# A change to a kernel

A Trainium2 kernel in raw Bass. Each change is traced through the code before it is run; then its result is given, and at the end why.

## The inputs

From the reference program:

~~~python
kernel_name = 'mk_gnn_resnorm_d1_gnn_r8_da2d11'
~~~

The reference program's inputs, by name, type and shape:

~~~text
x: float32 [6250, 128]
src: int32 [100000]
dst: int32 [100000]
L0_gnn_W_msg_1: float32 [128, 128]
L0_gnn_b_msg_1: float32 [128]
L0_gnn_W_msg_2: float32 [128, 128]
L0_gnn_b_msg_2: float32 [128]
L0_gnn_W_msg_3: float32 [128, 128]
L0_gnn_b_msg_3: float32 [128]
L0_gnn_W_att_1: float32 [256, 1]
L0_gnn_b_att_1: float32 [1]
L0_gnn_W_att_2: float32 [256, 1]
L0_gnn_b_att_2: float32 [1]
L0_gnn_W_att_3: float32 [256, 1]
L0_gnn_b_att_3: float32 [1]
L0_gnn_W_c1: float32 [256, 128]
L0_gnn_b_c1: float32 [128]
L0_gnn_W_c2: float32 [128, 128]
L0_gnn_b_c2: float32 [128]
~~~

## The kernel

This version passes the check below. Parts that the changes do not touch are left out, as marked.

~~~python
import concourse.bass as bass
import concourse.mybir as mybir
from contextlib import ExitStack
P = 128
HEADS = 3
WIN = 48
TILES = 2
GROUP = TILES * P
ROW = P + HEADS
CHUNK = 4
COLS = CHUNK * P
DONE = float(1 << 20)
FLT_MAX = 3.4028234663852886e38
EPS = 1e-5
RING = 8
N_EXP = 3
N_WT = 4
N_SUM = 3
N_QW = 2
REGS = 16
def gnn_program(nc, x, src, dst, w_msg, b_msg, w_att, b_att, w_c1, b_c1, w_c2, b_c2, table, out):
    f32, bf16, i32 = mybir.dt.float32, mybir.dt.bfloat16, mybir.dt.int32
    ALU, ACT, AX = mybir.AluOpType, mybir.ActivationFunctionType, mybir.AxisListType.X
    n_nodes = x.shape[0]
    n_edges = src.shape[0]
    n_blocks = -(-n_nodes // P)
    n_cols = n_blocks * P
    n_pad = -(-max(n_cols, n_nodes + WIN) // 32) * 32
    n_chunks = -(-n_blocks // CHUNK)
    n_groups = -(-n_edges // GROUP)
    n_rows = -(-n_groups // P)
    full_groups = n_edges // GROUP
    tail_edges = n_edges - full_groups * GROUP
    def blocks_of(c):
        return min(CHUNK, n_blocks - c * CHUNK)
    def nodes_of(c):
        return min(COLS, n_nodes - c * COLS)
    def block_nodes(i):
        return min(P, n_nodes - i * P)
    def tile_edges(g, h):
        return min(P, n_edges - g * GROUP - h * P)
    ctx = ExitStack()
    with ctx:
        def sb(name, shape, dt=f32):
            return ctx.enter_context(nc.sbuf_tensor(name, shape, dt))
        def sem(name):
            return ctx.enter_context(nc.semaphore(name))
        x_rows = sb("x_rows", [P, n_blocks, P])
        x_t = sb("x_t", [P, n_cols])
        acc = sb("acc", [P, HEADS + 1, n_pad])
        split = sb("split", [3 * HEADS, n_pad], bf16)
# ... lines 52 to 54 left out
        wc1 = sb("wc1", [P, 2, P])
# ... lines 56 to 63 left out
        ident = sb("ident", [P, P])
        ident_bf = sb("ident_bf", [P, P], bf16)
        pick = sb("pick", [3 * HEADS, HEADS, P], bf16)
# ... lines 67 to 71 left out
        eps_col = sb("eps_col", [P, 1])
# ... lines 73 to 82 left out
        WORK = 5400
        work = sb("work", [P, WORK])
        def area(at, *dims):
            n = 1
            for d in dims:
                n *= d
            view = work[:, at:at + n]
            if len(dims) == 2:
                view = view.rearrange("p (a b) -> p a b", a=dims[0])
            if len(dims) == 3:
                view = view.rearrange("p (a b c) -> p a b c", a=dims[0], b=dims[1])
            if len(dims) == 4:
                view = view.rearrange("p (a b c d) -> p a b c d", a=dims[0], b=dims[1], c=dims[2])
            return view, at + n
        bank = [ctx.enter_context(nc.psum_tensor(f"bank{i}", [P, 512], f32)) for i in range(8)]
        def bank_bf(i):
            return bank[i][:, :].bitcast(bf16)
        h1, at = area(0, 2, COLS)
        h2, at = area(at, 2, COLS)
        msg, at = area(at, 2, CHUNK, P)
        rows, at = area(at, 2, CHUNK, ROW)
        src_f, at = area(at, n_rows, GROUP)
# ... lines 105 to 133 left out
        SPLIT_STEPS = 5
        def split_parts(dve, chain, blocks):
            value = per_node[:, blocks, 0:HEADS]
            for j in range(3):
                part = parts[:, blocks, j * HEADS:(j + 1) * HEADS]
                chain(dve.tensor_copy(part, value))
                if j < 2:
                    chain(dve.tensor_tensor(part_rest[:, blocks, :], value, part, ALU.subtract))
                    value = part_rest[:, blocks, :]
        def transpose_parts(pe, to, blocks):
            for i in blocks:
                at = (i - blocks[0]) * P
                last = pe.transpose(to[0:3 * HEADS, at:at + P], parts[:, i, :], ident_bf[:, :])
            return last
        def chained(eng, s):
            count = [0]
            def chain(instruction):
                count[0] += 1
                instruction.then_inc(s, 1)
                eng.wait_ge(s, count[0])
                return count[0]
            return chain
        def column(v):
            return v.rearrange("(p o) -> p o", o=1)
        with nc.Block() as block:
            @block.sync
            def _(sp):
                for c in range(n_chunks):
                    n = nodes_of(c)
                    if n == COLS:
                        to = x_rows[:, c * CHUNK:(c + 1) * CHUNK, :]
                        of = x[c * COLS:(c + 1) * COLS, :].rearrange("(i p) f -> p i f", p=P)
                    else:
                        assert n <= P
                        to, of = x_rows[0:n, c * CHUNK, :], x[c * COLS:n_nodes, :]
                    sp.dma_start(to, of).then_inc(s_x[c], 16)
                sp.wait_ge(s_idz, 2)
                for j, ids in enumerate((src, dst)):
                    r, done = 0, 0
                    for r in range(full_groups // P):
                        sp.dma_start(ids_i[:, j, r, :],
                                      ids[r * P * GROUP:(r + 1) * P * GROUP].rearrange("(p e) -> p e", e=GROUP)
                                      ).then_inc(s_ids, 16)
                        done = (r + 1) * P
                    left = full_groups - done
                    if left:
                        sp.dma_start(ids_i[0:left, j, done // P, :],
                                      ids[done * GROUP:full_groups * GROUP].rearrange("(p e) -> p e", e=GROUP)
                                      ).then_inc(s_ids, 16)
                    if tail_edges:
                        p, r = full_groups % P, full_groups // P
                        sp.dma_start(ids_i[p:p + 1, j, r, 0:tail_edges],
                                      ids[full_groups * GROUP:n_edges].rearrange("(p e) -> p e", p=1)
                                      ).then_inc(s_ids, 16)
                for to, of in ((bc1[:, :], column(b_c1)), (bc2_all[:, :], b_c2.partition_broadcast(P)),
                               (wc1[:, :, :], w_c1.rearrange("(h p) f -> p h f", p=P)), (wc2[:, :], w_c2)):
                    sp.dma_start(to, of).then_inc(s_wu, 16)
                for c in range(n_chunks):
                    n = nodes_of(c)
                    sp.wait_ge(s_row, c + 1)
                    if n == COLS:
                        to = table[c * COLS:(c + 1) * COLS, :].rearrange("(i p) f -> p i f", p=P)
                        of = rows[:, c % 2, :, :]
                    else:
                        to, of = table[c * COLS:n_nodes, :], rows[0:n, c % 2, 0, :]
                    sp.dma_start(to, of).then_inc(s_tab[c % 2], 16)
                for j in range(2):
                    sp.wait_ge(s_tab[j], 16 * len(range(j, n_chunks, 2)))
            @block.scalar
            def _(act):
                for to, of, s in ((w1, w_msg[0], s_wb[0]), (b1, column(b_msg[0]), s_wb[0]),
                                  (w2, w_msg[1], s_wb[1]), (b2, column(b_msg[1]), s_wb[1]),
                                  (w3, w_msg[2], s_wb[2]), (b3_all, b_msg[2].partition_broadcast(P), s_wb[2])):
                    act.dma_start(to[:, :], of).then_inc(s, 16)
                act.wait_ge(s_wb[0], 32)
                for c in range(n_chunks + 4):
                    if c < n_chunks:
                        n = nodes_of(c)
                        act.wait_ge(s_tr, c + 1)
                        act.copy(x_t[:, c * COLS:c * COLS + n], bank[T_BANK][:, 0:n]).then_inc(s_xt, 1)
                    if 1 <= c <= n_chunks:
                        n = nodes_of(c - 1)
                        act.wait_ge(s_l1, c)
                        if c >= 3:
                            act.wait_ge(s_l2, c - 2)
                        act.activation(h1[:, (c - 1) % 2, 0:n], bank[L1_BANK][:, 0:n], ACT.Relu,
                                       bias=b1[:, 0:1]).then_inc(s_h1, 1)
                    if c >= 4:
                        d, n = c - 4, blocks_of(c - 4) * P
                        act.wait_ge(s_pt, d + 1)
                        act.copy(split[:, d * COLS:d * COLS + n],
                                 bank_bf(PARTS_BANK)[0:3 * HEADS, 0:n]).then_inc(s_pc, 1)
            @block.vector
            def _(dve):
                chain = chained(dve, s_cdve)
                dve.memset(eps_col[:, :], EPS)
                dve.memset(split[:, n_cols:n_pad], 0.0)
                dve.memset(x_t[:, n_nodes:n_cols], 0.0)
                chain(dve.memset(per_node[:, :, :], 0.0))
                dve.wait_ge(s_const, 6)
                chain(dve.tensor_copy(ident_bf[:, :], ident[:, :]))
                chain(dve.tensor_copy(columns[:, :], columns_i[:, :]))
                dve.wait_ge(s_wb[1], 32)
                split_chain = chained(dve, s_split)
                for c in range(n_chunks + 1):
                    if c < n_chunks:
                        n = nodes_of(c)
                        dve.wait_ge(s_l2, c + 1)
                        if c >= 2:
                            dve.wait_ge(s_l3, c - 1)
                        dve.tensor_scalar(h2[:, c % 2, 0:n], bank[L2_BANK][:, 0:n], b2[:, 0:1], 0.0,
                                          ALU.add, ALU.max).then_inc(s_h2, 1)
                    if c == 0:
                        dve.wait_ge(s_wb[2], 32)
                        dve.wait_ge(s_wl, 16 * 3 * HEADS)
                        dve.wait_ge(s_wu, 64)
                    if c >= 1:
# ... lines 251 to 259 left out
                        dve.tensor_tensor(per_node[0:m, mine, 0:HEADS], logits[:, :, HEADS:2 * HEADS],
                                          b_logit[0:m, :].unsqueeze(1).to_broadcast([m, nb, HEADS]),
                                          ALU.add).then_inc(s_pq, 1)
                        dve.tensor_tensor(msg[0:m, d % 2, 0:nb, :],
                                          bank[L3_BANK + d % 2][0:m, 0:nb * P].rearrange(
                                              "p (i f) -> p i f", f=P),
                                          b3_all[0:m, :].unsqueeze(1).to_broadcast([m, nb, P]),
                                          ALU.add).then_inc(s_msg, 1)
                        dve.wait_ge(s_tr, d + 1)
                        here = x_rows[0:m, mine, :]
# ... lines 270 to 282 left out
            @block.gpsimd
            def _(pool):
                pool.memset(ids_i[:, 0, :, :], 0).then_inc(s_idz, 1)
                pool.memset(ids_i[:, 1, :, :], int(DONE)).then_inc(s_idz, 1)
                pool.memset(ident[:, :], 0.0).then_inc(s_const, 1)
                pool.memset(pick[:, :, :], 0.0).then_inc(s_const, 1)
                pool.iota(columns_i[:, :], pattern=[[1, WIN]], base=0,
                          channel_multiplier=0).then_inc(s_const, 1)
                pool.wait_ge(s_const, 3)
                pool.affine_select(out=ident[:, :], in_=ident[:, :], compare_op=ALU.not_equal, fill=1.0,
                                   base=0, pattern=[[-1, P]], channel_multiplier=1).then_inc(s_const, 1)
                for part in range(3):
                    pool.affine_select(out=pick[:, :, :], in_=pick[:, :, :], compare_op=ALU.not_equal,
                                       fill=1.0, base=-HEADS * part, pattern=[[-1, HEADS], [0, P]],
                                       channel_multiplier=1).then_inc(s_const, 1)
                    pool.wait_ge(s_const, 5 + part)
                for k in range(HEADS):
                    for h in range(2):
                        pool.dma_start(w_logit[:, h * HEADS + k:h * HEADS + k + 1],
                                       w_att[k][h * P:(h + 1) * P, :]).then_inc(s_wl, 16)
                    pool.dma_start(b_logit[:, k:k + 1], b_att[k].partition_broadcast(P)).then_inc(s_wl, 16)
                step = -(-HEADS * n_pad // n_chunks)
                acc_flat = acc[:, 0:HEADS, :].rearrange("p k n -> p (k n)")
                pool.memset(acc[:, HEADS, n_ids:n_pad], 0.0)
                for c in range(n_chunks):
                    pool.memset(acc_flat[:, c * step:min((c + 1) * step, HEADS * n_pad)], 0.0)
                    nb, m = blocks_of(c), min(nodes_of(c), P)
                    pool.wait_ge(s_msg, c + 1)
                    pool.tensor_scalar_max(rows[0:m, c % 2, 0:nb, 0:P], msg[0:m, c % 2, 0:nb, :],
                                           0.0).then_inc(s_row, 1)
                    if c == n_chunks // 2 + 1:
                        pool.wait_ge(s_idf, 1)
                        pool.memset(acc[:, HEADS, 0:n_ids], 0.0)
            @block.tensor
            def _(pe):
                pe.wait_ge(s_const, 4)
                for s in range(n_chunks + 4):
                    if s < n_chunks:
                        c = s
                        pe.wait_ge(s_x[c], 16)
                        if c >= 1:
                            pe.wait_ge(s_xt, c)
                        for i in range(blocks_of(c)):
                            m = block_nodes(c * CHUNK + i)
                            last = pe.transpose(bank[T_BANK][:, i * P:i * P + m],
                                                x_rows[0:m, c * CHUNK + i, :], ident[0:m, 0:m])
                        last.then_inc(s_tr, 1)
                    if 0 <= s - 1 < n_chunks:
                        c, n = s - 1, nodes_of(s - 1)
                        if c == 0:
                            pe.wait_ge(s_wb[0], 32)
                        pe.wait_ge(s_xt, c + 1)
                        if c >= 1:
                            pe.wait_ge(s_h1, c)
                        pe.matmul(bank[L1_BANK][:, 0:n], w1[:, :], x_t[:, c * COLS:c * COLS + n],
                                  start=True, stop=True).then_inc(s_l1, 1)
                    if 0 <= s - 2 < n_chunks:
                        c, n = s - 2, nodes_of(s - 2)
                        if c == 0:
                            pe.wait_ge(s_wb[1], 32)
                        pe.wait_ge(s_h1, c + 1)
                        if c >= 1:
                            pe.wait_ge(s_h2, c)
                        pe.matmul(bank[L2_BANK][:, 0:n], w2[:, :], h1[:, c % 2, 0:n],
                                  start=True, stop=True).then_inc(s_l2, 1)
                    if 0 <= s - 4 < n_chunks:
                        c = s - 4
                        if c == 0:
                            pe.wait_ge(s_cdve, 2)
                        pe.wait_ge(s_split, SPLIT_STEPS * (c + 1))
                        if c >= 1:
                            pe.wait_ge(s_pc, c)
                        transpose_parts(pe, bank_bf(PARTS_BANK),
                                        range(c * CHUNK, c * CHUNK + blocks_of(c))).then_inc(s_pt, 1)
                    if 0 <= s - 3 < n_chunks:
                        c = s - 3
# ... lines 359 to 364 left out
                        if c >= 2:
                            pe.wait_ge(s_msg, c - 1)
                        for i in range(blocks_of(c)):
                            b = c * CHUNK + i
                            m = block_nodes(b)
                            pe.matmul(bank[L3_BANK + c % 2][0:m, i * P:(i + 1) * P],
# ... lines 371 to 384 left out
        gath, at = area(0, RING * TILES, ROW)
# ... lines 386 to 388 left out
        expo, at = area(at, N_EXP, HEADS + 1, TILES * WIN)
        mask, at = area(at, N_EXP, TILES, WIN)
        wt, at = area(at, N_WT, HEADS + 1, TILES * WIN)
        a_sum, at = area(at, N_WT, TILES, HEADS + 1)
        assert at <= WORK
        s_first = sem("s_first")
        s_prep = sem("s_prep")
        s_ptr = sem("s_ptr")
        s_gath = [sem(f"s_gath{j}") for j in range(RING * TILES)]
# ... lines 398 to 405 left out
        s_last = sem("s_last")
        more_reg = nc.alloc_registers("more")
        nc.br("pass_start")
        with nc.body("pass_start", valid_engines=mybir.ALL_ENGINES):
            with nc.Block() as block:
                def window_registers(eng):
                    regs = {}
                    def window(g):
                        if g % REGS == 0:
                            n = min(REGS, n_groups - g)
                            fresh = [eng.alloc_register(f"win{g + j}") for j in range(n)]
                            eng.load(fresh, win_row[0:1, g:g + n])
                            for j in range(n):
                                regs[g + j] = eng.snap(fresh[j], donate=True, min_val=0, max_val=n_nodes)
                        return regs.pop(g)
                    return window
                @block.gpsimd
                def _(pool):
                    for g in range(n_groups):
                        if g >= RING:
                            pool.wait_ge(s_sum, g - RING + 1)
                        for h in range(TILES):
                            m = tile_edges(g, h)
                            slot = (g % RING) * TILES + h
                            pool.indirect_dma_start(
                                out=gath[0:m, slot, :], out_offset=None, in_=table[:, :],
                                in_offset=bass.IndirectOffsetOnAxis(ap=src_t[0:m, h, g:g + 1], axis=0),
                            ).then_inc(s_gath[slot], 16)
                def rows_landed(eng, g, h):
                    eng.wait_ge(s_gath[(g % RING) * TILES + h], 16 * (g // RING + 1))
                @block.tensor
                def _(pe):
                    pe.wait_ge(s_prep, 3)
                    for h in range(TILES):
                        for r in range(n_rows):
                            last = pe.transpose(bank[h][:, r * P:(r + 1) * P],
                                                dist[:, r, h * P:(h + 1) * P], ident[:, :])
                    last.then_inc(s_ptr, 1)
                    for r in range(n_rows):
                        pe.transpose(bank[2][0:1, r * P:(r + 1) * P], win_col[:, r:r + 1], ident[:, :])
                    pe.wait_ge(s_prep, 6)
                    pe.transpose(bank[3][0:1, 0:P], least[:, :], ident[:, :]).then_inc(s_ptr, 1)
                    pe.wait_ge(s_prep, 9)
                    window = window_registers(pe)
                    def q_window(g):
                        start = window(g)
                        if g >= N_QW:
                            pe.wait_ge(s_exp, g - N_QW + 1)
                        for k in range(HEADS):
                            last = pe.matmul(bank[g % N_QW][:, k * WIN:(k + 1) * WIN], pick[:, k, :],
                                             split[:, bass.ds(start, WIN)], start=True, stop=True)
                        last.then_inc(s_qw, 1)
                    for g in range(N_QW):
                        q_window(g)
                    pe.wait_ge(s_fill, 1)
                    for g in range(n_groups):
                        sums = bank[N_QW + g % N_SUM]
                        tiles = [h for h in range(TILES) if tile_edges(g, h) > 0]
                        pe.wait_ge(s_wt, g + 1)
                        if g >= N_SUM:
                            pe.wait_ge(s_acc, g - N_SUM + 1)
                        for h in tiles:
                            m = tile_edges(g, h)
                            rows_landed(pe, g, h)
                            pe.matmul(sums[:, 0:HEADS * WIN],
                                      gath[0:m, (g % RING) * TILES + h, 0:P],
                                      wt[0:m, g % N_WT, 0:HEADS, h * WIN:(h + 1) * WIN],
                                      start=h == tiles[0], stop=h == tiles[-1])
                        pe.wait_ge(s_as, g + 1)
                        for h in tiles:
                            m = tile_edges(g, h)
                            last = pe.matmul(sums[0:HEADS + 1, HEADS * WIN:(HEADS + 1) * WIN],
                                             a_sum[0:m, g % N_WT, h, :],
                                             wt[0:m, g % N_WT, HEADS, h * WIN:(h + 1) * WIN],
                                             start=h == tiles[0], stop=h == tiles[-1])
                        last.then_inc(s_sum, 1)
                        if g + N_QW < n_groups:
                            q_window(g + N_QW)
                @block.scalar
                def _(act):
                    for g in range(n_groups):
                        act.wait_ge(s_qw, g + 1)
                        if g >= N_EXP:
                            act.wait_ge(s_wt, g - N_EXP + 1)
                        for h in range(TILES):
                            m = tile_edges(g, h)
                            rows_landed(act, g, h)
                            slot = (g % RING) * TILES + h
                            for k in range(HEADS):
                                last = act.activation(expo[0:m, g % N_EXP, k, h * WIN:(h + 1) * WIN],
                                                      bank[g % N_QW][0:m, k * WIN:(k + 1) * WIN], ACT.Exp,
                                                      bias=gath[0:m, slot, P + k:P + k + 1])
                        last.then_inc(s_exp, 1)
                @block.vector
                def _(dve):
# ... lines 501 to 526 left out
                    def masks(g):
                        if g >= N_EXP:
                            dve.wait_ge(s_wt, g - N_EXP + 1)
                        for h in range(TILES):
                            last = dve.tensor_scalar(mask[:, g % N_EXP, h, :], columns[:, :],
                                                     dst_t[:, h, g:g + 1], FLT_MAX, ALU.is_equal, ALU.mult)
                        last.then_inc(s_mask, 1)
                    def add_sums(g):
                        start = window(g)
                        dve.wait_ge(s_sum, g + 1)
                        if g >= 1:
                            dve.wait_ge(s_acc, g)
                        here = acc[:, :, bass.ds(start, WIN)]
                        dve.tensor_tensor(here, here,
                                          bank[N_QW + g % N_SUM][:, 0:(HEADS + 1) * WIN].rearrange(
                                              "p (k w) -> p k w", w=WIN), ALU.add).then_inc(s_acc, 1)
                    masks(0)
                    for g in range(n_groups):
# ... lines 545 to 551 left out
                        dve.scalar_tensor_tensor(wt[:, g % N_WT, :, :], expo[:, g % N_EXP, :, :], 1.0,
                                                 both.unsqueeze(1).to_broadcast([P, HEADS + 1, TILES * WIN]),
                                                 ALU.max, ALU.min).then_inc(s_wt, 1)
                        if g >= 1:
                            add_sums(g - 1)
                        dve.wait_ge(s_wt, g + 1)
                        dve.tensor_reduce(
                            a_sum[:, g % N_WT, :, 0:HEADS].rearrange("p h k -> p k h"),
                            wt[:, g % N_WT, 0:HEADS, :].rearrange("p k (h w) -> p k h w", h=TILES),
                            AX, ALU.add).then_inc(s_as, 1)
                    add_sums(n_groups - 1)
            nc.regs_load(more_reg, more[0:1, 0:1])
            nc.all_engine_barrier(sems_to_clear=range(s_first.num, s_last.num + 1))
            nc.br_cmp(more_reg, 0, on_true="pass_end", on_false="pass_start", comp_op="IS_EQ",
                      engines=mybir.ALL_ENGINES)
        nc.switch_bb("pass_end")
        hidden, at = area(0, 2, COLS)
        y, at = area(at, 3, CHUNK, P)
        res, at = area(at, 3, CHUNK, P)
        stats, at = area(at, 2, CHUNK, 6)
        moments, at = area(at, 2, CHUNK, 2)
        deviation, at = area(at, 2, CHUNK)
        assert at <= WORK
        s_at = sem("s_at")
        s_d3 = sem("s_d3")
        s_pt3 = sem("s_pt3")
        s_pc3 = sem("s_pc3")
        s_bs = sem("s_bs")
        s_sc = sem("s_sc")
        s_01 = sem("s_01")
        s_u1 = sem("s_u1")
        s_hid = sem("s_hid")
        s_u2 = sem("s_u2")
        s_y = sem("s_y")
        s_chain = sem("s_chain")
        s_var = sem("s_var")
        s_dev = sem("s_dev")
        s_res = sem("s_res")
        s_out = [sem(f"s_out{j}") for j in range(3)]
        SCALE_STEPS = 3 + SPLIT_STEPS
        BANK_BLOCKS = 8
        scale_blocks = [range(i, min(i + BANK_BLOCKS, n_blocks)) for i in range(0, n_blocks, BANK_BLOCKS)]
        n_part_banks = len(scale_blocks)
        with nc.Block() as block:
            @block.tensor
            def _(pe):
                for i in range(n_blocks):
                    last = pe.transpose(bank[7][:, i * 4:(i + 1) * 4], acc[0:4, HEADS, i * P:(i + 1) * P],
                                        ident[0:4, 0:4])
                last.then_inc(s_at, 1)
                for b, blocks in enumerate(scale_blocks):
                    pe.wait_ge(s_d3, SCALE_STEPS * (1 if b == 0 else 2))
                    transpose_parts(pe, bank_bf(b), blocks).then_inc(s_pt3, 1)
                pe.wait_ge(s_pc3, n_part_banks)
                def broadcast(c):
                    if c >= 1:
                        pe.wait_ge(s_sc, c)
                    n = nodes_of(c)
                    for k in range(HEADS):
                        last = pe.matmul(bank[k][:, 0:n], pick[:, k, :], split[:, c * COLS:c * COLS + n],
                                         start=True, stop=True)
                    last.then_inc(s_bs, 1)
                def second(c):
                    pe.wait_ge(s_hid, c + 1)
                    if c >= 2:
                        pe.wait_ge(s_y, c - 1)
                    for i in range(blocks_of(c)):
                        m = block_nodes(c * CHUNK + i)
                        last = pe.matmul(bank[5 + c % 2][0:m, i * P:(i + 1) * P],
                                         hidden[:, c % 2, i * P:i * P + m], wc2[:, :], start=True, stop=True)
                    last.then_inc(s_u2, 1)
                broadcast(0)
                for c in range(n_chunks):
                    n = nodes_of(c)
                    cols = slice(c * COLS, c * COLS + n)
                    if c >= 2:
                        pe.wait_ge(s_hid, c - 1)
                    pe.matmul(bank[3 + c % 2][:, 0:n], wc1[:, 0, :], x_t[:, cols], start=True, stop=False)
                    if c + 1 < n_chunks:
                        broadcast(c + 1)
                    pe.wait_ge(s_sc, c + 1)
                    pe.matmul(bank[3 + c % 2][:, 0:n], wc1[:, 1, :], acc[:, 2, cols], start=False, stop=False)
                    pe.wait_ge(s_01, c + 1)
                    pe.matmul(bank[3 + c % 2][:, 0:n], wc1[:, 1, :], acc[:, 0, cols],
                              start=False, stop=True).then_inc(s_u1, 1)
                    if c >= 1:
                        second(c - 1)
                second(n_chunks - 1)
            @block.gpsimd
            def _(pool):
                for c in range(n_chunks):
                    cols = slice(c * COLS, c * COLS + nodes_of(c))
                    pool.wait_ge(s_sc, c + 1)
                    pool.tensor_tensor(acc[:, 0, cols], acc[:, 0, cols], acc[:, 1, cols],
                                       ALU.add).then_inc(s_01, 1)
            @block.scalar
            def _(act):
                for b, blocks in enumerate(scale_blocks):
                    act.wait_ge(s_pt3, b + 1)
                    act.copy(split[:, blocks[0] * P:(blocks[-1] + 1) * P],
                             bank_bf(b)[0:3 * HEADS, 0:len(blocks) * P]).then_inc(s_pc3, 1)
                def deviations(c):
                    m, nb = min(nodes_of(c), P), blocks_of(c)
                    act.wait_ge(s_var, c + 1)
                    act.activation(deviation[0:m, c % 2, 0:nb], moments[0:m, c % 2, 0:nb, 1], ACT.Sqrt,
                                   bias=eps_col[0:m, 0:1]).then_inc(s_dev, 1)
                for c in range(n_chunks):
                    n = nodes_of(c)
                    act.wait_ge(s_u1, c + 1)
                    if c >= 2:
                        act.wait_ge(s_u2, c - 1)
                    act.activation(hidden[:, c % 2, 0:n], bank[3 + c % 2][:, 0:n], ACT.Relu,
                                   bias=bc1[:, 0:1]).then_inc(s_hid, 1)
                    if c >= 1:
                        deviations(c - 1)
                deviations(n_chunks - 1)
            @block.vector
            def _(dve):
                chain = chained(dve, s_d3)
                dve.wait_ge(s_at, 1)
                for blocks in (slice(0, BANK_BLOCKS), slice(BANK_BLOCKS, n_blocks)):
                    some = per_node[:, blocks, :]
                    n = blocks.stop - blocks.start
                    chain(dve.tensor_scalar_max(some, bank[7][:, blocks.start * 4:blocks.stop * 4].rearrange(
                        "p (i j) -> p i j", j=4), 1.0))
                    chain(dve.reciprocal(some, some))
                    chain(dve.scalar_tensor_tensor(
                        some[:, :, 0:HEADS], some[:, :, 0:HEADS], 1.0 / HEADS,
                        some[:, :, HEADS:HEADS + 1].to_broadcast([P, n, HEADS]), ALU.mult, ALU.mult))
                    split_parts(dve, chain, blocks)
                chain = chained(dve, s_chain)
                def scale(c):
                    cols = slice(c * COLS, c * COLS + nodes_of(c))
                    dve.wait_ge(s_bs, c + 1)
                    for k in range(HEADS):
                        last = dve.tensor_tensor(acc[:, k, cols], acc[:, k, cols],
                                                 bank[k][:, 0:nodes_of(c)], ALU.mult)
                    last.then_inc(s_sc, 1)
                def moments_of(c):
                    m, nb = min(nodes_of(c), P), blocks_of(c)
                    dve.wait_ge(s_u2, c + 1)
                    if c >= 3:
                        dve.wait_ge(s_res, c - 2)
                    dve.tensor_tensor(y[0:m, c % 3, 0:nb, :],
                                      bank[5 + c % 2][0:m, 0:nb * P].rearrange("p (i f) -> p i f", f=P),
                                      x_rows[0:m, c * CHUNK:c * CHUNK + nb, :], ALU.add).then_inc(s_y, 1)
                    dve.wait_ge(s_y, c + 1)
                    for i in range(nb):
                        last = dve.bn_stats(stats[0:m, c % 2, i, :], y[0:m, c % 3, i, :])
                    chain(last)
                    for i in range(nb):
                        last = dve.bn_aggr(moments[0:m, c % 2, i, :], stats[0:m, c % 2, i, :])
                    last.then_inc(s_var, 1)
                def normalise(c):
                    m, nb = min(nodes_of(c), P), blocks_of(c)
                    dve.wait_ge(s_dev, c + 1)
                    chain(dve.reciprocal(deviation[0:m, c % 2, 0:nb], deviation[0:m, c % 2, 0:nb]))
                    if c >= 3:
                        dve.wait_ge(s_out[c % 3], 16 * (c // 3))
                    for i in range(nb):
                        last = dve.tensor_scalar(res[0:m, c % 3, i, :], y[0:m, c % 3, i, :],
                                                 moments[0:m, c % 2, i, 0:1], deviation[0:m, c % 2, i:i + 1],
                                                 ALU.subtract, ALU.mult)
                    last.then_inc(s_res, 1)
                scale(0)
                for c in range(n_chunks + 2):
                    if c + 1 < n_chunks:
                        scale(c + 1)
                    if 0 <= c - 1 < n_chunks:
                        moments_of(c - 1)
                    if 0 <= c - 2 < n_chunks:
                        normalise(c - 2)
            @block.sync
            def _(sp):
                for c in range(n_chunks):
                    n = nodes_of(c)
                    sp.wait_ge(s_res, c + 1)
                    if n == COLS:
                        to = out[c * COLS:(c + 1) * COLS, :].rearrange("(i p) f -> p i f", p=P)
                        of = res[:, c % 3, :, :]
                    else:
                        to, of = out[c * COLS:n_nodes, :], res[0:n, c % 3, 0, :]
                    sp.dma_start(to, of).then_inc(s_out[c % 3], 16)
                for j in range(3):
                    sp.wait_ge(s_out[j], 16 * len(range(j, n_chunks, 3)))
_INS = ["x", "src", "dst",
        "L0_gnn_W_msg_1", "L0_gnn_W_msg_2", "L0_gnn_W_msg_3", "L0_gnn_b_msg_1", "L0_gnn_b_msg_2", "L0_gnn_b_msg_3",
        "L0_gnn_W_att_1", "L0_gnn_W_att_2", "L0_gnn_W_att_3", "L0_gnn_b_att_1", "L0_gnn_b_att_2", "L0_gnn_b_att_3",
        "L0_gnn_W_c1", "L0_gnn_b_c1", "L0_gnn_W_c2", "L0_gnn_b_c2"]
def kernel(**inputs):
# ... lines 742 to 746 left out
    for name in _INS:
        v = np.ascontiguousarray(inputs[name])
        arrays[f"in_{name}"] = v
        a[name.replace("L0_gnn_", "")] = nc.dram_tensor(
            f"in_{name}", v.shape, mybir.dt.from_np(v.dtype), kind="ExternalInput").ap()
    n, d = inputs["x"].shape
    table = nc.dram_tensor("message_table", (n, ROW), mybir.dt.float32, kind="Internal").ap()
    out = nc.dram_tensor("out", (n, d), mybir.dt.float32, kind="ExternalOutput").ap()
# ... lines 755 to 760 left out
~~~

## The check

Each version is built for the chip and then run in the instruction-level simulator with its race detector on. The run must end, and the outputs must be finite and agree with the reference within bounds. A version can fail by a data race, a semaphore race, a deadlock, NaN or inf, wrong values, a read of memory that it has not written, or a refusal by the build. The simulator fills memory that was never written with NaN and refuses most reads of bytes that still belong to an earlier tile.

## Change 1, to the kernel above

~~~diff
--- before.py
+++ after.py
@@ -206,7 +206,7 @@
                                   (w3, w_msg[2], s_wb[2]), (b3_all, b_msg[2].partition_broadcast(P), s_wb[2])):
                     act.dma_start(to[:, :], of).then_inc(s, 16)
                 act.wait_ge(s_wb[0], 32)
-                for c in range(n_chunks + 4):
+                for c in range(n_chunks + 5):
                     if c < n_chunks:
                         n = nodes_of(c)
                         act.wait_ge(s_tr, c + 1)
@@ -218,8 +218,8 @@
                             act.wait_ge(s_l2, c - 2)
                         act.activation(h1[:, (c - 1) % 2, 0:n], bank[L1_BANK][:, 0:n], ACT.Relu,
                                        bias=b1[:, 0:1]).then_inc(s_h1, 1)
-                    if c >= 4:
-                        d, n = c - 4, blocks_of(c - 4) * P
+                    if c >= 5:
+                        d, n = c - 5, blocks_of(c - 5) * P
                         act.wait_ge(s_pt, d + 1)
                         act.copy(split[:, d * COLS:d * COLS + n],
                                  bank_bf(PARTS_BANK)[0:3 * HEADS, 0:n]).then_inc(s_pc, 1)
@@ -316,7 +316,7 @@
             @block.tensor
             def _(pe):
                 pe.wait_ge(s_const, 4)
-                for s in range(n_chunks + 4):
+                for s in range(n_chunks + 5):
                     if s < n_chunks:
                         c = s
                         pe.wait_ge(s_x[c], 16)
@@ -345,8 +345,8 @@
                             pe.wait_ge(s_h2, c)
                         pe.matmul(bank[L2_BANK][:, 0:n], w2[:, :], h1[:, c % 2, 0:n],
                                   start=True, stop=True).then_inc(s_l2, 1)
-                    if 0 <= s - 4 < n_chunks:
-                        c = s - 4
+                    if 0 <= s - 5 < n_chunks:
+                        c = s - 5
                         if c == 0:
                             pe.wait_ge(s_cdve, 2)
                         pe.wait_ge(s_split, SPLIT_STEPS * (c + 1))
@@ -431,6 +431,10 @@
                                 out=gath[0:m, slot, :], out_offset=None, in_=table[:, :],
                                 in_offset=bass.IndirectOffsetOnAxis(ap=src_t[0:m, h, g:g + 1], axis=0),
                             ).then_inc(s_gath[slot], 16)
+                    for j in range(RING * TILES):
+                        pool.wait_ge(s_gath[j], 16 * sum(
+                            (g % RING) * TILES + h == j for g in range(n_groups) for h in range(TILES)
+                            if tile_edges(g, h) > 0))
                 def rows_landed(eng, g, h):
                     eng.wait_ge(s_gath[(g % RING) * TILES + h], 16 * (g // RING + 1))
                 @block.tensor
@@ -561,79 +565,113 @@
                             AX, ALU.add).then_inc(s_as, 1)
                     add_sums(n_groups - 1)
             nc.regs_load(more_reg, more[0:1, 0:1])
+            nc.br_cmp(more_reg, 0, on_true="pass_end", on_false="pass_again", comp_op="IS_EQ",
+                      engines=mybir.ALL_ENGINES)
+        with nc.body("pass_again", valid_engines=mybir.ALL_ENGINES):
+            nc.gpsimd.dma_reset(range(s_first.num, s_last.num + 1))
             nc.all_engine_barrier(sems_to_clear=range(s_first.num, s_last.num + 1))
-            nc.br_cmp(more_reg, 0, on_true="pass_end", on_false="pass_start", comp_op="IS_EQ",
-                      engines=mybir.ALL_ENGINES)
+            nc.br("pass_start")
         nc.switch_bb("pass_end")
         hidden, at = area(0, 2, COLS)
         y, at = area(at, 3, CHUNK, P)
         res, at = area(at, 3, CHUNK, P)
-        stats, at = area(at, 2, CHUNK, 6)
-        moments, at = area(at, 2, CHUNK, 2)
-        deviation, at = area(at, 2, CHUNK)
+        square, at = area(at, CHUNK, P)
+        total, at = area(at, 3, CHUNK)
+        less_mean, at = area(at, 3, CHUNK)
+        spread, at = area(at, 3, CHUNK)
+        deviation, at = area(at, 3, CHUNK)
+        shift, at = area(at, 3, CHUNK)
         assert at <= WORK
+        BANK_BLOCKS = 8
+        SCALE_STEPS = 3 + SPLIT_STEPS
+        stretches = [range(0, CHUNK), range(CHUNK, CHUNK + BANK_BLOCKS), range(CHUNK + BANK_BLOCKS, n_blocks)]
+        loads = [(n, stretch[i:i + BANK_BLOCKS]) for n, stretch in enumerate(stretches)
+                 for i in range(0, len(stretch), BANK_BLOCKS)]
+        HEAD_BANKS, U1_BANKS, U2_BANKS = (0, 1, 2), (3, 4), (5, 6)
+        SUMS_BANKS, LOAD_BANKS = (7, U1_BANKS[1], 7), U2_BANKS
         s_at = sem("s_at")
         s_d3 = sem("s_d3")
         s_pt3 = sem("s_pt3")
         s_pc3 = sem("s_pc3")
         s_bs = sem("s_bs")
         s_sc = sem("s_sc")
-        s_01 = sem("s_01")
+        s_hs = sem("s_hs")
         s_u1 = sem("s_u1")
         s_hid = sem("s_hid")
         s_u2 = sem("s_u2")
         s_y = sem("s_y")
-        s_chain = sem("s_chain")
-        s_var = sem("s_var")
+        s_mean = sem("s_mean")
+        s_sq = sem("s_sq")
         s_dev = sem("s_dev")
+        s_rec = sem("s_rec")
+        s_sh = sem("s_sh")
         s_res = sem("s_res")
         s_out = [sem(f"s_out{j}") for j in range(3)]
-        SCALE_STEPS = 3 + SPLIT_STEPS
-        BANK_BLOCKS = 8
-        scale_blocks = [range(i, min(i + BANK_BLOCKS, n_blocks)) for i in range(0, n_blocks, BANK_BLOCKS)]
-        n_part_banks = len(scale_blocks)
         with nc.Block() as block:
             @block.tensor
             def _(pe):
-                for i in range(n_blocks):
-                    last = pe.transpose(bank[7][:, i * 4:(i + 1) * 4], acc[0:4, HEADS, i * P:(i + 1) * P],
-                                        ident[0:4, 0:4])
-                last.then_inc(s_at, 1)
-                for b, blocks in enumerate(scale_blocks):
-                    pe.wait_ge(s_d3, SCALE_STEPS * (1 if b == 0 else 2))
-                    transpose_parts(pe, bank_bf(b), blocks).then_inc(s_pt3, 1)
-                pe.wait_ge(s_pc3, n_part_banks)
+                def sums(n):
+                    if n == 2:
+                        pe.wait_ge(s_d3, 1)
+                    for i in stretches[n]:
+                        last = pe.transpose(bank[SUMS_BANKS[n]][:, i * 4:(i + 1) * 4],
+                                            acc[0:4, HEADS, i * P:(i + 1) * P], ident[0:4, 0:4])
+                    last.then_inc(s_at, 1)
+                def scales(b):
+                    n, blocks = loads[b]
+                    pe.wait_ge(s_d3, SCALE_STEPS * (n + 1))
+                    if b >= 2:
+                        pe.wait_ge(s_pc3, b - 1)
+                    transpose_parts(pe, bank_bf(LOAD_BANKS[b % 2]), blocks).then_inc(s_pt3, 1)
                 def broadcast(c):
                     if c >= 1:
                         pe.wait_ge(s_sc, c)
+                    pe.wait_ge(s_pc3, 1 + next(b for b, (_, blocks) in enumerate(loads)
+                                               if c * CHUNK + blocks_of(c) - 1 in blocks))
                     n = nodes_of(c)
                     for k in range(HEADS):
-                        last = pe.matmul(bank[k][:, 0:n], pick[:, k, :], split[:, c * COLS:c * COLS + n],
-                                         start=True, stop=True)
+                        last = pe.matmul(bank[HEAD_BANKS[k]][:, 0:n], pick[:, k, :],
+                                         split[:, c * COLS:c * COLS + n], start=True, stop=True)
                     last.then_inc(s_bs, 1)
+                def first_of_x(c):
+                    n = nodes_of(c)
+                    if c == 1:
+                        pe.wait_ge(s_d3, SCALE_STEPS + 1)
+                    if c >= 2:
+                        pe.wait_ge(s_hid, c - 1)
+                    pe.matmul(bank[U1_BANKS[c % 2]][:, 0:n], wc1[:, 0, :], x_t[:, c * COLS:c * COLS + n],
+                              start=True, stop=False)
+                def first_of_neighbours(c):
+                    n = nodes_of(c)
+                    pe.wait_ge(s_hs, 2 * (c + 1))
+                    pe.matmul(bank[U1_BANKS[c % 2]][:, 0:n], wc1[:, 1, :], acc[:, 0, c * COLS:c * COLS + n],
+                              start=False, stop=True).then_inc(s_u1, 1)
                 def second(c):
                     pe.wait_ge(s_hid, c + 1)
-                    if c >= 2:
+                    if c < 2:
+                        pe.wait_ge(s_pc3, len(loads))
+                    else:
                         pe.wait_ge(s_y, c - 1)
                     for i in range(blocks_of(c)):
                         m = block_nodes(c * CHUNK + i)
-                        last = pe.matmul(bank[5 + c % 2][0:m, i * P:(i + 1) * P],
+                        last = pe.matmul(bank[U2_BANKS[c % 2]][0:m, i * P:(i + 1) * P],
                                          hidden[:, c % 2, i * P:i * P + m], wc2[:, :], start=True, stop=True)
                     last.then_inc(s_u2, 1)
+                sums(0)
+                sums(1)
+                first_of_x(0)
+                scales(0)
                 broadcast(0)
+                sums(2)
+                scales(1)
                 for c in range(n_chunks):
-                    n = nodes_of(c)
-                    cols = slice(c * COLS, c * COLS + n)
-                    if c >= 2:
-                        pe.wait_ge(s_hid, c - 1)
-                    pe.matmul(bank[3 + c % 2][:, 0:n], wc1[:, 0, :], x_t[:, cols], start=True, stop=False)
                     if c + 1 < n_chunks:
                         broadcast(c + 1)
-                    pe.wait_ge(s_sc, c + 1)
-                    pe.matmul(bank[3 + c % 2][:, 0:n], wc1[:, 1, :], acc[:, 2, cols], start=False, stop=False)
-                    pe.wait_ge(s_01, c + 1)
-                    pe.matmul(bank[3 + c % 2][:, 0:n], wc1[:, 1, :], acc[:, 0, cols],
-                              start=False, stop=True).then_inc(s_u1, 1)
+                        first_of_x(c + 1)
+                    if c == 0:
+                        for b in range(2, len(loads)):
+                            scales(b)
+                    first_of_neighbours(c)
                     if c >= 1:
                         second(c - 1)
                 second(n_chunks - 1)
@@ -642,85 +680,115 @@
                 for c in range(n_chunks):
                     cols = slice(c * COLS, c * COLS + nodes_of(c))
                     pool.wait_ge(s_sc, c + 1)
-                    pool.tensor_tensor(acc[:, 0, cols], acc[:, 0, cols], acc[:, 1, cols],
-                                       ALU.add).then_inc(s_01, 1)
+                    for k in range(1, HEADS):
+                        if k > 1:
+                            pool.wait_ge(s_hs, 2 * c + k - 1)
+                        pool.tensor_tensor(acc[:, 0, cols], acc[:, 0, cols], acc[:, k, cols],
+                                           ALU.add).then_inc(s_hs, 1)
             @block.scalar
             def _(act):
-                for b, blocks in enumerate(scale_blocks):
+                def copy_scales(b):
+                    _, blocks = loads[b]
                     act.wait_ge(s_pt3, b + 1)
                     act.copy(split[:, blocks[0] * P:(blocks[-1] + 1) * P],
-                             bank_bf(b)[0:3 * HEADS, 0:len(blocks) * P]).then_inc(s_pc3, 1)
-                def deviations(c):
-                    m, nb = min(nodes_of(c), P), blocks_of(c)
-                    act.wait_ge(s_var, c + 1)
-                    act.activation(deviation[0:m, c % 2, 0:nb], moments[0:m, c % 2, 0:nb, 1], ACT.Sqrt,
-                                   bias=eps_col[0:m, 0:1]).then_inc(s_dev, 1)
-                for c in range(n_chunks):
+                             bank_bf(LOAD_BANKS[b % 2])[0:3 * HEADS, 0:len(blocks) * P]).then_inc(s_pc3, 1)
+                def relu(c):
                     n = nodes_of(c)
                     act.wait_ge(s_u1, c + 1)
                     if c >= 2:
                         act.wait_ge(s_u2, c - 1)
-                    act.activation(hidden[:, c % 2, 0:n], bank[3 + c % 2][:, 0:n], ACT.Relu,
+                    act.activation(hidden[:, c % 2, 0:n], bank[U1_BANKS[c % 2]][:, 0:n], ACT.Relu,
                                    bias=bc1[:, 0:1]).then_inc(s_hid, 1)
+                def deviations(c):
+                    m, nb = min(nodes_of(c), P), blocks_of(c)
+                    act.wait_ge(s_mean, c + 1)
                     if c >= 1:
+                        act.wait_ge(s_sq, c)
+                    for i in range(nb):
+                        last = act.activation(square[0:m, i, :], y[0:m, c % 3, i, :], ACT.Square,
+                                              bias=less_mean[0:m, c % 3, i:i + 1],
+                                              accum_out=spread[0:m, c % 3, i:i + 1])
+                    last.then_inc(s_sq, 1)
+                    act.wait_ge(s_sq, c + 1)
+                    act.activation(deviation[0:m, c % 3, 0:nb], spread[0:m, c % 3, 0:nb], ACT.Sqrt,
+                                   bias=eps_col[0:m, 0:1], scale=1.0 / P).then_inc(s_dev, 1)
+                def normalise(c):
+                    m, nb = min(nodes_of(c), P), blocks_of(c)
+                    act.wait_ge(s_sh, c + 1)
+                    if c >= 3:
+                        act.wait_ge(s_out[c % 3], 16 * (c // 3))
+                    for i in range(nb):
+                        last = act.activation(res[0:m, c % 3, i, :], y[0:m, c % 3, i, :], ACT.Identity,
+                                              bias=shift[0:m, c % 3, i:i + 1],
+                                              scale=deviation[0:m, c % 3, i:i + 1])
+                    last.then_inc(s_res, 1)
+                copy_scales(0)
+                copy_scales(1)
+                for b in range(2, len(loads)):
+                    copy_scales(b)
+                for c in range(n_chunks + 2):
+                    if c < n_chunks:
+                        relu(c)
+                    if 0 <= c - 1 < n_chunks:
                         deviations(c - 1)
-                deviations(n_chunks - 1)
+                    if 0 <= c - 2 < n_chunks:
+                        normalise(c - 2)
             @block.vector
             def _(dve):
                 chain = chained(dve, s_d3)
-                dve.wait_ge(s_at, 1)
-                for blocks in (slice(0, BANK_BLOCKS), slice(BANK_BLOCKS, n_blocks)):
+                def scales(n):
+                    blocks = slice(stretches[n].start, stretches[n].stop)
                     some = per_node[:, blocks, :]
-                    n = blocks.stop - blocks.start
-                    chain(dve.tensor_scalar_max(some, bank[7][:, blocks.start * 4:blocks.stop * 4].rearrange(
-                        "p (i j) -> p i j", j=4), 1.0))
+                    dve.wait_ge(s_at, n + 1)
+                    chain(dve.tensor_scalar_max(
+                        some, bank[SUMS_BANKS[n]][:, blocks.start * 4:blocks.stop * 4].rearrange(
+                            "p (i j) -> p i j", j=4), 1.0))
                     chain(dve.reciprocal(some, some))
                     chain(dve.scalar_tensor_tensor(
                         some[:, :, 0:HEADS], some[:, :, 0:HEADS], 1.0 / HEADS,
-                        some[:, :, HEADS:HEADS + 1].to_broadcast([P, n, HEADS]), ALU.mult, ALU.mult))
+                        some[:, :, HEADS:HEADS + 1].to_broadcast([P, len(stretches[n]), HEADS]),
+                        ALU.mult, ALU.mult))
                     split_parts(dve, chain, blocks)
-                chain = chained(dve, s_chain)
                 def scale(c):
                     cols = slice(c * COLS, c * COLS + nodes_of(c))
                     dve.wait_ge(s_bs, c + 1)
                     for k in range(HEADS):
                         last = dve.tensor_tensor(acc[:, k, cols], acc[:, k, cols],
-                                                 bank[k][:, 0:nodes_of(c)], ALU.mult)
+                                                 bank[HEAD_BANKS[k]][:, 0:nodes_of(c)], ALU.mult)
                     last.then_inc(s_sc, 1)
-                def moments_of(c):
+                def residual(c):
                     m, nb = min(nodes_of(c), P), blocks_of(c)
                     dve.wait_ge(s_u2, c + 1)
                     if c >= 3:
                         dve.wait_ge(s_res, c - 2)
-                    dve.tensor_tensor(y[0:m, c % 3, 0:nb, :],
-                                      bank[5 + c % 2][0:m, 0:nb * P].rearrange("p (i f) -> p i f", f=P),
-                                      x_rows[0:m, c * CHUNK:c * CHUNK + nb, :], ALU.add).then_inc(s_y, 1)
+                    for i in range(nb):
+                        last = dve.scalar_tensor_tensor(
+                            y[0:m, c % 3, i, :], bank[U2_BANKS[c % 2]][0:m, i * P:(i + 1) * P], 0.0,
+                            x_rows[0:m, c * CHUNK + i, :], ALU.add, ALU.add,
+                            accum_out=total[0:m, c % 3, i:i + 1])
+                    last.then_inc(s_y, 1)
                     dve.wait_ge(s_y, c + 1)
-                    for i in range(nb):
-                        last = dve.bn_stats(stats[0:m, c % 2, i, :], y[0:m, c % 3, i, :])
-                    chain(last)
-                    for i in range(nb):
-                        last = dve.bn_aggr(moments[0:m, c % 2, i, :], stats[0:m, c % 2, i, :])
-                    last.then_inc(s_var, 1)
-                def normalise(c):
+                    dve.tensor_scalar(less_mean[0:m, c % 3, 0:nb], total[0:m, c % 3, 0:nb], -1.0 / P, None,
+                                      ALU.mult).then_inc(s_mean, 1)
+                def factors(c):
                     m, nb = min(nodes_of(c), P), blocks_of(c)
                     dve.wait_ge(s_dev, c + 1)
-                    chain(dve.reciprocal(deviation[0:m, c % 2, 0:nb], deviation[0:m, c % 2, 0:nb]))
-                    if c >= 3:
-                        dve.wait_ge(s_out[c % 3], 16 * (c // 3))
-                    for i in range(nb):
-                        last = dve.tensor_scalar(res[0:m, c % 3, i, :], y[0:m, c % 3, i, :],
-                                                 moments[0:m, c % 2, i, 0:1], deviation[0:m, c % 2, i:i + 1],
-                                                 ALU.subtract, ALU.mult)
-                    last.then_inc(s_res, 1)
+                    dve.reciprocal(deviation[0:m, c % 3, 0:nb],
+                                   deviation[0:m, c % 3, 0:nb]).then_inc(s_rec, 1)
+                    dve.wait_ge(s_rec, c + 1)
+                    dve.tensor_tensor(shift[0:m, c % 3, 0:nb], less_mean[0:m, c % 3, 0:nb],
+                                      deviation[0:m, c % 3, 0:nb], ALU.mult).then_inc(s_sh, 1)
+                scales(0)
+                scales(1)
                 scale(0)
+                scales(2)
                 for c in range(n_chunks + 2):
                     if c + 1 < n_chunks:
                         scale(c + 1)
                     if 0 <= c - 1 < n_chunks:
-                        moments_of(c - 1)
+                        residual(c - 1)
                     if 0 <= c - 2 < n_chunks:
-                        normalise(c - 2)
+                        factors(c - 2)
             @block.sync
             def _(sp):
                 for c in range(n_chunks):
~~~

### Trace

1. Hunks in order.
 - Phase-one ACT and PE loops grow from `n_chunks + 4` to `+ 5`. The parts transpose and the `split` copy move one trip later (`s_pt`, `s_pc`, `PARTS_BANK`).
 - Pool in the pass waits for every `s_gath[j]` at its end.
 - The pass end branches first. A new body `pass_again` does `dma_reset`, the clearing barrier and a branch back.
 - The phase-three work layout is new: `square`, `total`, `less_mean`, `spread`, `deviation`, `shift`.
 - Node scaling comes in stretches 0..3, 4..11, 12.., with sums in banks 7, 4, 7 and loads in banks 5, 6.
 - PE order is new: `first_of_x`, `first_of_neighbours`.
 - Pool adds heads 1 and 2 (`s_hs`).
 - ACT takes the variance, root and normalising. DVE takes residual and factors.

2. Phase one: can the later parts step deadlock? PE trip s transposes chunk s after `wait_ge(s_xt, s)`, which ACT meets in trip s-1. Before that, ACT trip s-2 waits `s_pt` >= s-6, and PE trip s-2 issued parts of chunk s-7, giving s-6. At s=5, PE waits `s_split` 5; DVE makes that in its trip 1 after L3 of chunk 0, issued at PE trip 3. The last parts chunk is n_chunks-1 at s=n_chunks+4, inside the range on both engines. The `s_pc` wait of c is unchanged. Lines 359 to 364 are unseen; the move is only later, and the indices agree.

3. Gather waits. Slot j gets 16 per group g with g % 8 == j // 2. The sum counts exactly those, skipping a tile without edges. `rows_landed` on ACT already waits for every h, so both tiles exist in the passing kernel. With fewer than 8 groups the wait value is 0. These close.

4. Is anything lost where the `more == 0` path skips the barrier? Work is reused by `hidden` from offset 0, over `gath`. `nc.regs_load(more_reg, more[0:1, 0:1])` runs straight after the Block in the passing code, with no wait, on every engine, though an engine wrote `more` inside the Block. So the Block's end must already order the engines. Phase one to `pass_start` also reuses `work` and the banks with only a Block's end in the printed lines. Gather bytes have landed by step 3. Phase-three semaphores are newly allocated, so uncleared pass semaphores are not read.

5. Clearing race in `pass_again`? Pool's `dma_reset` names `s_first..s_last` before the barrier. All waits on them lie inside the Block, and every gather increment is waited for by Pool. No increment remains when the reset starts. The reset's exact working is not shown in the code, nor does the Trainium skill say; it is a residual risk.

6. Space: 2*512 = 1024, y 1536, res 1536, square 512, five of 12 = 60. The total is 4668 of 5400 elements.

7. Semaphore walk of the start. PE: sums(0) -> bank 7, `s_at` 1; sums(1) -> bank 4, `s_at` 2; first_of_x(0) -> bank 3. scales(0) waits `s_d3` 8; DVE's chain gives 3 + 5 = 8 per stretch. ACT copies, `s_pc3` 1. broadcast(0) finds block 3 in load 0, waits 1. sums(2) waits `s_d3` 1, so the stretch-0 read of bank 7 is complete. scales(1) waits 16. DVE scales(1) needs `s_at` 2, met. DVE scale(0) needs `s_bs` 1, met, then scales(2) needs `s_at` 3, issued before PE's wait for 16. No cycle here.

8. PE trip 0: broadcast(1) waits `s_sc` 1 and `s_pc3` 2 (block 7 in load 1). first_of_x(1) writes bank 4 after `s_d3` 9, the first instruction of DVE's second stretch, which read bank 4. scales(2) waits 24 and `s_pc3` 1, so bank 5 is free; DVE reaches 24 without another broadcast. ACT copies every load before relu(0), and PE issues every load before first_of_neighbours(0). broadcast(3) needs block 15, load 2, hence 3; chunk 2 ends at block 11, load 1, hence 2. The stretches assume more than 12 blocks; x is printed as [6250, 128], so `n_blocks` is 49.

9. Do open groups spoil each other? Chunk 0 is open in bank 3 from first_of_x(0). Transposes go to banks 5, 7, 6 and broadcasts to 0..2; chunk 1 opens bank 4. PSUM clears its written bits per bank, so bank 3 keeps its partial sum. first_of_x(2) at trip 1 waits `s_hid` 1, relu(0) having read bank 3. second(0) and second(1) wait for all loads before banks 5 and 6; second(2) waits `s_y` 1.

10. Head sum. Pool for chunk c waits `s_sc` c+1; k=1 gives `s_hs` 2c+1; k=2 waits for 2c+1 and gives 2c+2. PE waits 2(c+1). DVE's next scale touches other columns. The removed matmul over `acc[:, 2]` is covered by k=2. The operands are SBUF, legal for Pool.

11. Middle trips, c=4. PE: broadcast(5) needs scale(4), from DVE trip 3. first_of_x(5) needs relu(3); ACT reaches it after normalise(1) and deviations(2) of its trips 3 and earlier: trip 3 begins with relu(3), behind trip 2's deviations(1) and normalise(0). These need residual(1) and factors(0), both in DVE trip 2. residual(3), DVE trip 4, waits `s_res` 1, normalise(0), ACT trip 2, whose factors(0) is DVE trip 2. second(3) waits `s_y` 2, residual(1), DVE trip 2. No backward edge. At the tail, ACT and DVE both run `n_chunks + 2`, covering normalise and factors of the last chunk.

12. Same-engine read after write. `less_mean` reads `total` after `wait_ge(s_y, c + 1)`; Sqrt reads `spread` after `wait_ge(s_sq, c + 1)`; `shift` reads `deviation` after `s_rec`. The increments sit on the last of nb instructions; the ScalarE and VectorE queues are strict FIFO in the Trainium skill's PSUM page, so the last completion covers the earlier ones.

13. Slot reuse at c=3, slot 0. DVE writes `y`, `total` and `less_mean` after `s_res` 1, meaning normalise(0) ended; that followed `s_sh` 1, thus `s_dev` 1. ACT writes `spread` and `deviation` only after `s_mean` 4, which follows the same wait. `shift` of factors(3) comes later on DVE. `res` waits `s_out[0]` 16. `square` is guarded by `s_sq` c.

14. Operands and values. The residual instruction has one PSUM input, legal on VectorE, and its SBUF output starts at partition 0. Accumulated sum times -1/128 is minus the mean. Square with that bias gives the centred square, its sum scaled by 1/128 plus EPS under the root. Identity computes y * r + (-mean * r), as before. Per-partition scale and bias are allowed on ScalarE. The short last chunk uses rows 0:m throughout, so no unwritten row is read.

15. Weighing: no ordering fault, deadlock or unwritten read appears. The riskiest new access is first_of_x(1) into bank 4 over the sums, closed by `pe.wait_ge(s_d3, SCALE_STEPS + 1)`. What remains is the `dma_reset` with its barrier. The forecast is a pass.

Verdict before the run: it passes the check (chance of passing: 80 in 100).

### Result

The version passed the check.

## Why change 1 passed

A near version failed with a data race:

~~~text
PsumBankConflict: PSUM bank conflict (core 0): DVE READ(bank7) and the earlier PE WRITE(bank7) both use PSUM bank 7, partitions 0-31, and nothing orders them: the earlier instruction is PE instruction #2992 and engine DVE is only synchronized with PE instructions through #2984.
Prior Instruction I-20697 :  PE Matmult out=[dt.float32@bank7_set+44:[[512, 128], [1, 4]]] in=[dt.float32@ident_set:[[128, 4], [1, 4]], dt.float32@acc_set+20320:[[25216, 4], [1, 128]]] start_tensor_calc=True stop_tensor_calc=True is_transpose=True tile_size=(32, 128) tile_position=(0, 0)  update:S[s_at]++1
[cut]
~~~

From that version to this one:

~~~diff
--- before.py
+++ after.py
@@ -588,6 +588,6 @@
         loads = [(n, stretch[i:i + BANK_BLOCKS]) for n, stretch in enumerate(stretches)
                  for i in range(0, len(stretch), BANK_BLOCKS)]
-        SUMS_BANK, LOAD_BANKS = 7, (5, 6)
         HEAD_BANKS, U1_BANKS, U2_BANKS = (0, 1, 2), (3, 4), (5, 6)
+        SUMS_BANKS, LOAD_BANKS = (7, U1_BANKS[1], 7), U2_BANKS
         s_at = sem("s_at")
         s_d3 = sem("s_d3")
@@ -612,6 +612,8 @@
             def _(pe):
                 def sums(n):
+                    if n == 2:
+                        pe.wait_ge(s_d3, 1)
                     for i in stretches[n]:
-                        last = pe.transpose(bank[SUMS_BANK][:, i * 4:(i + 1) * 4],
+                        last = pe.transpose(bank[SUMS_BANKS[n]][:, i * 4:(i + 1) * 4],
                                             acc[0:4, HEADS, i * P:(i + 1) * P], ident[0:4, 0:4])
                     last.then_inc(s_at, 1)
@@ -634,4 +636,6 @@
                 def first_of_x(c):
                     n = nodes_of(c)
+                    if c == 1:
+                        pe.wait_ge(s_d3, SCALE_STEPS + 1)
                     if c >= 2:
                         pe.wait_ge(s_hid, c - 1)
@@ -738,5 +742,5 @@
                     dve.wait_ge(s_at, n + 1)
                     chain(dve.tensor_scalar_max(
-                        some, bank[SUMS_BANK][:, blocks.start * 4:blocks.stop * 4].rearrange(
+                        some, bank[SUMS_BANKS[n]][:, blocks.start * 4:blocks.stop * 4].rearrange(
                             "p (i j) -> p i j", j=4), 1.0))
                     chain(dve.reciprocal(some, some))
~~~

The rule is stated by the message and by the Trainium skill's PSUM page: two engines must not touch one bank and quadrant unordered, even at different columns.

In the near version all sums went to bank 7. PE issued `sums(0)` and `sums(1)` back to back, while DVE's first `tensor_scalar_max` waited only for `s_at` 1. The message fits this. `bank7_set+44` is column 4 * 11, block 11, the last of stretch 4 to 11, and it carries the `s_at` increment. #2992 lies eight transposes after #2984, so DVE was ordered only behind `sums(0)`. That the reader is stretch 0's `tensor_scalar_max` is likely, since the DVE instruction is not named.

Here `SUMS_BANKS` is (7, 4, 7), so `sums(1)` writes bank 4 while DVE reads bank 7. Returning to bank 7 is guarded by `pe.wait_ge(s_d3, 1)`, which follows DVE's first read.

Borrowing bank 4 creates the next weak place, because `first_of_x(1)` writes it. `pe.wait_ge(s_d3, SCALE_STEPS + 1)` waits for 9, the completion of the second stretch's read. No PE write to bank 7 follows `sums(2)`, and DVE's last read of it waits for `s_at` 3.

On a chip. No chip run of this version is shown, and a pass in the simulator leaves that open.

The trace in hindsight. The forecast was right. Step 7 decided it: `sums(1)` goes to bank 4 while DVE reads bank 7.

Step 3, "With fewer than 8 groups the wait value is 0", is false for used slots. A slot with one gather waits 16; only unused slots wait 0.

Step 11, "ACT reaches it after normalise(1) and deviations(2)", is false. Both follow relu(3) in trip 3; the last of their kind before it are normalise(0) and deviations(1) of trip 2, as the same sentence then says.

Step 2 leaned on left-out lines, step 5 on unshown `dma_reset` behaviour. The pass settles these doubts for the checker's inputs and the paths executed on them only.

To carry over. When one engine's PSUM writes are cut into stretches that another engine reads one by one, check for each stretch that the next write to the same bank and quadrant waits for the read, or the read for that write. Where a bank is borrowed to avoid that wait, check its next owner's first write too.
